# A change to a kernel

A Trainium2 kernel in raw Bass. Each change is traced through the code before it is run; then its result is given, and at the end why.

## The inputs

The reference program's inputs, by name, type and shape:

~~~text
x: float32 [2, 2048, 512]
ctx_1024: float32 [2, 77, 512]
mask_BxSxS2_ik1: int32 [2, 2048, 77]
L0_xattn_gamma: float32 [512]
L0_xattn_beta: float32 [512]
L0_ffn_qw: float32 [512, 512]
L0_ffn_qb: float32 [512]
L0_ffn_kw: float32 [512, 128]
L0_ffn_kb: float32 [128]
L0_ffn_vw: float32 [512, 128]
L0_ffn_vb: float32 [128]
L0_ffn_ow: float32 [512, 512]
L0_ffn_ob: float32 [512]
L0_ffn_gate_w: float32 [512, 8]
L0_ffn_w1: float32 [8, 512, 1024]
L0_ffn_w2: float32 [8, 1024, 512]
L0_ffn_norm1_w: float32 [512]
L0_ffn_norm2_w: float32 [512]
~~~

## The kernel

This version passes the check below. Parts that the changes do not touch are left out, as marked.

~~~python
from contextlib import ExitStack
import concourse.bass as bass
from concourse import mybir
F32 = mybir.dt.float32
F32R = mybir.dt.float32r
I32 = mybir.dt.int32
U32 = mybir.dt.uint32
ALU = mybir.AluOpType
ACT = mybir.ActivationFunctionType
AXX = mybir.AxisListType.X
P = 128
B, S, D = 2, 2048, 512
N = B * S
CT = 77
DK = D // P
H, KV, HD = 16, 4, 32
G = H // KV
CH = 512
TT = CH // P
NC = N // CH
# ... lines 21 to 28 stand in the diff
class Scope:
    taken = set()
# ... lines 31 to 37 left out
    def sb(self, name, shape, dt=F32):
        return self.stack.enter_context(self.nc.sbuf_tensor(f"{self.tag}_{name}", shape, dt))
    def ps(self, name, shape, dt=F32):
        return self.stack.enter_context(self.nc.psum_tensor(f"{self.tag}_{name}", shape, dt))
    def sem(self, name):
        handle = self.stack.enter_context(self.nc.semaphore(f"{self.tag}_{name}"))
        assert handle.num not in self.taken, "too many semaphores"
        self.taken.add(handle.num)
        return handle
# ... lines 47 to 59 left out
def over_rows(ap, rows=P):
    return ap.rearrange("(a n) -> a n", a=1).broadcast_to((rows, ap.shape[0]))
def phase_project(nc, x, ctx, mask, gamma, beta, qw, qb, kw, kb, vw, vb, ob, x1_d, y_d, qh_d, ql_d, kh_d, kl_d, v_d):
# ... lines 63 to 65 left out
    with Scope(nc, "p1") as s:
# ... lines 67 to 86 left out
        x1 = s.sb("x1", [P, TT, D])
# ... lines 88 to 98 left out
        rstd = s.sb("rstd", [P, 3, TT])
        half = s.sb("half", [P, TT])
# ... lines 101 to 127 left out
        x1_st, y_st, qa_st, qb_st, k_st, v_st = (s.sem(n) for n in ("x1_st", "y_st", "qa_st", "qb_st", "k_st", "v_st"))
        gate_sem = s.sem("gate")
        block = s.block()
        def gate(eng):
            eng.sem_inc(gate_sem, 1)
        @block.sync
        def _(sp):
            def load(c):
                sp.dma_start(X[:], x[bass.ds(c, 1)].rearrange("a (t p) d -> p (a t) d", p=P)).then_inc(x_in, 16)
                sp.dma_start(MK[:], mask[bass.ds(c, 1)].rearrange("a (t p) n -> p (a t) n", p=P)).then_inc(mask_in, 16)
            def hold(sem, n):
                sp.wait_ge(sem, n)
                gate(sp)
# ... lines 141 to 230 left out
        def _(act):
# ... lines 232 to 250 left out
            def exps(c, first=False):
# ... lines 252 to 255 left out
                for t in range(TT):
                    nc.scalar.activation(pr[:, t, :], lg[:, t, :], ACT.Exp, bias=nmx[:, t:t + 1],
                                         accum_out=psum_e[:, t:t + 1]).then_inc(pr_made, 1)
# ... lines 259 to 442 left out
        def _(pe):
# ... lines 444 to 517 left out
            with pe.Fori(2, NC) as i:
                chunk(i)
            transposes(NC - 1, y, y_made, y_tr, yl_made)
# ... lines 521 to 527 stand in the diff
    ORDER = [[BASE[kt] + EXTRA[g].get(kt, "") for kt in range(KT)] for g in range(KV)]
# ... lines 529 to 542 left out
    ROUTES, PLACED = 2 * TT + 3, 18
    ZR = 4
    NZ = E * CAP // (P * ZR)
# ... lines 546 to 550 left out
    MULTI = [n for n, tiles in enumerate(GROUPS) if len(tiles) > 1]
    GROUP_OF = {t: n for n, tiles in enumerate(GROUPS) for t in tiles}
    assert len(MULTI) % 2 == 0 and sum("".join(BASE).count(x) for x in "D") == NS
    def added(tile):
# ... lines 555 to 561 left out
    def slots(first, last):
# ... lines 563 to 590 left out
    with Scope(nc, "p2") as s:
        ident = s.sb("ident", [P, P])
        ones = s.sb("ones", [P, P])
        before = s.sb("before", [P, P])
        ow_hi = s.sb("ow_hi", [P, KV, D], F32R)
        ow_lo = s.sb("ow_lo", [P, KV, D], F32R)
        norm_row = s.sb("norm_row", [P, D])
        gw = s.sb("gw", [P, DK, 32])
        fold = s.sb("fold", [P, E])
        iota_e = s.sb("iota_e", [P, E])
        ecap = s.sb("ecap", [P, E])
        KS = s.sb("KS", [98, KV, S], F32R)
        QS = s.sb("QS", [98, KV, G, CH], F32R)
        VS = s.sb("VS", [P, KV, KT, HD])
        PR = s.sb("PR", [P, 6, G, CH])
        PP = s.sb("PP", [P, 2, G, CH])
        mxp = s.sb("mxp", [P, TT * G, S // CH])
        mxv = s.sb("mxv", [P, TT, G])
        mhl = s.sb("mhl", [P, TT, 2, G], F32R)
        mrow = s.sb("mrow", [2 * G, CH], F32R)
# ... lines 611 to 626 stand in the diff
        oh = s.sb("oh", [P, 2, TT, E])
        sel = s.sb("sel", [P, TT, E])
        sigm = s.sb("sigm", [P, TT, 2])
        wsum = s.sb("wsum", [P, TT])
        prefix = s.sb("prefix", [P, TT, E])
        base = s.sb("base", [P, TT + 1, E])
        room = s.sb("room", [P, TT, E])
# ... lines 634 to 641 stand in the diff
        ps_pv = s.ps("ps_pv", [P, CH])
        ps_den = s.ps("ps_den", [P, CH])
        (const_in, ident_made, const_made, owh_made, owl_made, zero_made, zero_st) = (
            s.sem(n) for n in ("const_in", "ident_made", "const_made", "owh_made", "owl_made", "zero_made", "zero_st"))
# ... lines 646 to 648 left out
        a_mm, a_read, mxv_made, mh_made, ml_made = (s.sem(n) for n in ("a_mm", "a_read", "mxv_made", "mh_made", "ml_made"))
        sc_mm, ex_made, add_made, pv_mm, den_mm = (s.sem(n) for n in ("sc_mm", "ex_made", "add_made", "pv_mm", "den_mm"))
# ... lines 651 to 657 stand in the diff
            eng.sem_inc(gate_sem, 1)
        def unit(c, g):
            return KV * c + g
        def per_expert(ap):
            return ap.rearrange("p (a e) -> p a e", a=1).broadcast_to((P, TT, E))
        @block.sync
        def _(sp):
            def hold(sem, n):
                sp.wait_ge(sem, n)
                gate(sp)
            def load(c, g):
                row = c // CB * CB
                heads = slice(G * HD * g, G * HD * (g + 1))
                for part, src in ((0, qh_d), (1, qh_d), (2, ql_d)):
                    sp.dma_start(f32(QS[32 * part:32 * part + 32, g, :, :]),
                                 src[bass.ds(c, 1), heads, :].rearrange("a (j d) q -> d (a j) q", d=HD)).then_inc(q_in[g], 16)
                for part, src in ((0, kh_d), (1, kl_d), (2, kh_d)):
                    sp.dma_start(f32(KS[32 * part:32 * part + 32, g, :]).rearrange("d (n q) -> d n q", n=CB),
                                 src[bass.ds(row, CB), HD * g:HD * (g + 1), :].rearrange("n d q -> d n q")).then_inc(q_in[g], 16)
                sp.dma_start(VS[:, g, :, :].rearrange("p (n t) d -> p n t d", n=CB),
# ... lines 678 to 701 stand in the diff
                    if g == 0 and not first:
                        load_y(c - 1)
                    if first:
                        with sp.Fori(NZ // KV * g, NZ // KV * (g + 1)) as i:
# ... lines 706 to 713 stand in the diff
                        hold(sc_mm, NSC * (unit(c, g) + 1))
                        hold(pv_mm, KT * (unit(c, g) + 1))
                        load(nxt, g)
            load(0, 0)
            ow_raw = PR[:, 0, :, :]
            sp.dma_start(ow_raw, ow.rearrange("(g p) n -> p g n", p=P)).then_inc(const_in, 16)
            sp.dma_start(norm_row[:], over_rows(norm1)).then_inc(const_in, 16)
            sp.wait_ge(dve_const, 1)
            sp.dma_start(gw[:, :, 0:E], gate_w.rearrange("(k p) e -> p k e", p=P)).then_inc(const_in, 16)
            for g in range(1, KV):
                load(0, g)
# ... lines 725 to 758 stand in the diff
                buf = MULTI.index(group) % 2
                if k == 1:
                    m = MULTI.index(group)
                    if m >= 2:
                        pool.wait_ge(den_mm, NS * u + MULTI[m - 2] + 1)
                    elif not first:
                        pool.wait_ge(den_mm, NS * (u - 1) + MULTI[m - 2] + 1)
                    pool.wait_ge(ex_made, NSC * u + G * (tile + 1))
                    nc.gpsimd.tensor_tensor(PP[:, buf, :, :], PR[:, tile_at(u, tile - 1), :, :], PR[:, tile_at(u, tile), :, :], ALU.add).then_inc(add_made, 1)
                else:
                    pool.wait_ge(ex_made, NSC * u + G * (tile + 1))
                    pool.wait_ge(add_made, len(ADDS) * u + n)
                    nc.gpsimd.tensor_tensor(PP[:, buf, :, :], PP[:, buf, :, :], PR[:, tile_at(u, tile), :, :], ALU.add).then_inc(add_made, 1)
# ... lines 772 to 777 left out
            def step(c, k):
                pool.wait_ge(placed, PLACED * c + k)
# ... lines 780 to 785 left out
            def rank(c, read):
# ... lines 787 to 796 left out
                nc.gpsimd.tensor_scalar(room[:], prefix[:], float(CAP), None, ALU.is_lt).then_inc(placed, 1)
                step(c, 9)
                nc.gpsimd.tensor_tensor(prefix[:], prefix[:], per_expert(ecap[:]), ALU.add).then_inc(placed, 1)
                step(c, 10)
                for m, of in enumerate((prefix, room)):
                    nc.gpsimd.tensor_tensor(prod[:, m, :, :, :], oh[:], of[:].rearrange("p (a t) e -> p a t e", a=1).broadcast_to((P, 2, TT, E)), ALU.mult).then_inc(placed, 1)
            def finish(c):
                pool.wait_ge(summed, c + 1)
# ... lines 805 to 820 stand in the diff
            def send(c, ns):
                pool.wait_ge(placed, PLACED * (c + 1))
                gate(pool)
# ... lines 824 to 830 stand in the diff
                    for n in range(len(ADDS)):
                        add(unit(c, g), n, first and g == 0)
# ... lines 833 to 857 left out
        def _(act):
# ... lines 859 to 884 left out
            def squares(c, t, projected):
# ... lines 886 to 892 stand in the diff
                act.wait_ge(exp_made, 2 * c + 1)
# ... lines 894 to 926 left out
        def _(dve):
# ... lines 928 to 930 left out
            def maximum(u, a, at):
                count, bank = at
# ... lines 933 to 943 left out
            def maxima_split(u, at, first=False):
                count, bank = at
# ... lines 946 to 954 left out
            def attend(u):
                dve.wait_ge(inverted, TT * u + TT)
                dve.wait_ge(pvs_made, u + 1)
                nc.vector.tensor_tensor(ps_den[:], pvs[:], ps_den[:], ALU.mult).then_inc(att_made, 1)
# ... lines 959 to 962 left out
            def project_out(c, t, at):
                count, bank = at
# ... lines 965 to 974 stand in the diff
                dve.wait_ge(a_mm, count + 1)
                nc.vector.tensor_copy(srT[:, t, :, :], ps_a[:, bank, :].rearrange("p (k n) -> p k n", k=DK)).then_inc(a_read, 1)
# ... lines 977 to 983 stand in the diff
                if c > 0:
                    dve.wait_ge(placed, PLACED * c)
                nc.vector.tensor_scalar(lgt[:], ps_a[:, bank, 0:TT * E].rearrange("p (t e) -> p t e", t=TT), 17.5, None, ALU.min).then_inc(a_read, 1)
            def top_two(c, read):
                dve.wait_ge(a_read, read)
                gate(dve)
                for t in range(TT):
                    nc.vector.max(top[:, t, :], lgt[:, t, :]).then_inc(route, 1)
            def top_indices(c):
                dve.wait_ge(route, ROUTES * c + TT)
                gate(dve)
                for t in range(TT):
# ... lines 996 to 1005 stand in the diff
            def invert_sigmoids(c):
                dve.wait_ge(exp_made, 2 * c + 2)
                nc.vector.reciprocal(sigm[:], sigm[:]).then_inc(inv_made, 1)
            def invert_sums(c):
                dve.wait_ge(placed, PLACED * c + 2)
                nc.vector.reciprocal(wsum[:], wsum[:]).then_inc(inv_made, 1)
            def ranks_out(c, at):
                count, bank = at
                dve.wait_ge(a_mm, count + 1)
                nc.vector.tensor_copy(rk[:], ps_a[:, bank, 0:2 * TT * E].rearrange("p (m t e) -> p m t e", m=2, t=TT)).then_inc(a_read, 1)
# ... lines 1016 to 1075 left out
            maxima_split(0, (NA + EARLY, (NA + EARLY) % AK), first=True)
            for g in range(KV):
# ... lines 1078 to 1085 stand in the diff
            body(NC - 1, last=True)
            for part in range(TT):
# ... lines 1088 to 1107 left out
        def _(pe):
            def take(at):
                count, bank = at
# ... lines 1111 to 1113 left out
            def score_maxima(g, a, at):
                t, j, kb = a // (G * CB), a // CB % G, a % CB
                bank = take(at)
                nc.tensor.matmul(ps_a[:, bank, :], QS[0:96, g, j, t * P:(t + 1) * P], KS[0:96, g, kb * CH:(kb + 1) * CH],
                                 start=True, stop=True).then_inc(a_mm, 1)
            def maxima_transposed(u, at):
                bank = take(at)
# ... lines 1121 to 1136 left out
            def denominators(u, n):
                tiles = GROUPS[n]
                if len(tiles) > 1:
                    pe.wait_ge(add_made, len(ADDS) * u + added(tiles[-1]))
                    src = PP[:, MULTI.index(n) % 2, :, :]
                else:
                    pe.wait_ge(ex_made, NSC * u + G * (tiles[0] + 1))
                    src = PR[:, tile_at(u, tiles[0]), :, :]
# ... lines 1145 to 1148 left out
            def project_out(c, t, at):
                bank = take(at)
# ... lines 1151 to 1157 left out
            def rows_transposed(c, t, at):
                bank = take(at)
# ... lines 1160 to 1163 left out
            def logits(c, at, rows_read):
                bank = take(at)
                pe.wait_ge(a_read, rows_read)
                for k in range(DK):
                    last = nc.tensor.matmul(ps_a[32 * k:32 * (k + 1), bank, :], gw[:, k, :], srT[:, :, k, :], start=True, stop=True)
                last.then_inc(a_mm, 1)
            def logits_summed(c, at, quarters_read):
# ... lines 1171 to 1177 stand in the diff
                pe.wait_ge(sel_made, c + 1)
                nc.tensor.matmul(ps_a[:, bank, 0:TT * E], before[:], sel[:].rearrange("p t e -> p (t e)"), start=True, stop=True)
                nc.tensor.matmul(ps_a[:, bank, TT * E:2 * TT * E], ones[:], sel[:].rearrange("p t e -> p (t e)"), start=True, stop=True).then_inc(a_mm, 1)
# ... lines 1181 to 1241 left out
            pe.wait_ge(q_in[1], 96)
            for a in range(EARLY):
# ... lines 1244 to 1250 stand in the diff
            body(0, first=True)
            for c in range(1, NC - 1):
# ... lines 1253 to 1260 left out
            for t in range(TT):
                rows_transposed(NC - 1, t, (TAIL + TT + t, (TAIL + TT + t) % AK))
# ... lines 1263 to 1288 stand in the diff
        hh = s.sb("hh", [P, 2, FK, WB * P], F32R)
        hl = s.sb("hl", [P, 2, FK, WB * P], F32R)
        YE = s.sb("YE", [P, 2, D])
        ps_t = s.ps("ps_t", [P, 2, CH])
        ps_h = s.ps("ps_h", [P, HB + 1, CH])
        ps_y = s.ps("ps_y", [P, 2, CH])
        ident_made = s.sem("ident_made")
        w1_in, w2_in, w1h_made, w1l_made, w2h_made, w2l_made = (s.sem(n) for n in ("w1_in", "w2_in", "w1h_made", "w1l_made", "w2h_made", "w2l_made"))
# ... lines 1297 to 1303 stand in the diff
        def hold(eng, sem, n):
# ... lines 1305 to 1311 stand in the diff
        def _(sp):
            def load_block(e, b):
# ... lines 1314 to 1325 stand in the diff
                        hold(sp, w1l_made, DK * (e + 1))
                        load_w1(e + 1)
                    if not last and b == 1:
                        hold(sp, w2l_made, FK * (e + 1))
                        load_w2(e + 1)
            load_w1(0)
# ... lines 1332 to 1360 stand in the diff
                act.wait_ge(w1_in, 16 * e + 16)
                if not (isinstance(e, int) and e == 0):
                    act.wait_ge(h_mm, FK * NB * e)
                for k in range(DK):
                    nc.scalar.activation(w1h[:, k, :], w1_raw[:, k, :], ACT.Copy).then_inc(w1h_made, 1)
            def split_w2(e, ks):
                if 0 in ks:
                    act.wait_ge(w2_in, 16 * e + 16)
# ... lines 1369 to 1411 left out
        def _(dve):
            def split_w1(e):
                for k in range(DK):
                    dve.wait_ge(w1h_made, DK * e + k + 1)
                    nc.vector.tensor_tensor(w1l[:, k, :], w1_raw[:, k, :], f32(w1h[:, k, :]), ALU.subtract).then_inc(w1l_made, 1)
            def split_w2(e, ks):
# ... lines 1418 to 1426 stand in the diff
            def hidden_low(e, b, with_w2=False, last=False):
                n = TILES[b] * P
                m = NB * e + b
                for f in range(FK):
                    dve.wait_ge(hh_made, FK * m + f + 1)
                    nc.vector.tensor_tensor(hl[:, b % 2, f, 0:n], hf[:, f % 2, 0:n], f32(hh[:, b % 2, f, 0:n]), ALU.subtract).then_inc(hl_made, 1)
                    if f in BETWEEN and not last:
# ... lines 1434 to 1460 stand in the diff
        @block.tensor
        def _(pe):
            def transposes(e, b, ks, first=False):
                m = NB * e + b
                if 0 in ks:
                    pe.wait_ge(xe_in[b % 2], 16 * (NB // 2 * e + b // 2) + 16)
                for k in ks:
# ... lines 1468 to 1502 left out
            def body(e, first=False, last=False):
                for b in range(NB):
# ... lines 1505 to 1507 left out
                    elif not first:
                        down(e - 1, NB - 1)
# ... lines 1510 to 1512 left out
            with pe.Fori(1, E - 1) as e:
                body(e)
            body(E - 1, last=True)
            down(E - 1, NB - 1)
# ... lines 1517 to 1591 stand in the diff
            for i in range(2):
# ... lines 1593 to 1645 stand in the diff
def kernel(**inputs):
# ... lines 1647 to 1658 left out
~~~

## The check

Each version is built for the chip and then run in the instruction-level simulator with its race detector on. The run must end, and the outputs must be finite and agree with the reference within bounds. A version can fail by a data race, a semaphore race, a deadlock, NaN or inf, wrong values, a read of memory that it has not written, or a refusal by the build. The simulator fills memory that was never written with NaN and refuses most reads of bytes that still belong to an earlier tile.

## Change 1, to the kernel above

~~~diff
--- before.py
+++ after.py
@@ -21,8 +21,9 @@
 CB = S // CH
 KT = S // P
 E, F = 8, 1024
+TOKEN, EXPERTS, WEIGHTS, DX = D, D + 1, D + 3, D + 16
 CAP = int(1.25 * N * 2 / E)
-KEEP = 1
+PRE = 4
 NEG = -9e15
 LN_EPS = 1e-5
 RMS_EPS = 1e-6
@@ -521,7 +522,7 @@
             for n in range(NM):
                 project(NC - 1, n)
             values_transposed(NC - 1)
-def phase_attend(nc, y_d, qh_d, ql_d, kh_d, kl_d, v_d, ow, norm1, gate_w, src_d, xe_d, slot_d, wt_d):
+def phase_attend(nc, y_d, qh_d, ql_d, kh_d, kl_d, v_d, ow, norm1, gate_w, src_d, xe_d):
     BASE = ["VABBABAB", "AVABAABBAB", "AVABABBAB", "VABBBAABA", "DABBABAAB", "ABBAVVBAB", "BAABBABV", "VAABABBAB",
             "VABAABBAB", "VVAABABBAB", "VAABBABABAV", "DABABBAAB", "ADABBAABB", "ABADABABAB", "ABBABABAVVVM", "BABBAABAD"]
     EXTRA = {0: {11: "O", 13: "O", 15: "O"}, 1: {1: "O", 10: "R", 11: "R", 12: "R", 13: "R"}, 2: {0: "L", 1: "N", 8: "K"}, 3: {}}
@@ -611,16 +612,14 @@
         pvs = s.sb("pvs", [P, CH])
         at_hi = s.sb("at_hi", [P, KV, CH], F32R)
         at_lo = s.sb("at_lo", [P, KV, CH], F32R)
-        SR = s.sb("SR", [P, 2, TT, D])
+        SR = s.sb("SR", [P, 2, TT, DX])
         srT = s.sb("srT", [P, TT, DK, P])
         sq = s.sb("sq", [P, D])
         ss = s.sb("ss", [P, TT])
         sv = s.sb("sv", [P, TT])
         sr_rstd = s.sb("sr_rstd", [P, TT])
         half = s.sb("half", [P, TT])
-        lgq = s.sb("lgq", [P, CH])
         lgt = s.sb("lgt", [P, TT, E])
-        topf = s.sb("topf", [P, TT, 2])
         top = s.sb("top", [P, TT, 8])
         topi = s.sb("topi", [P, TT, 8], U32)
         rk = s.sb("rk", [P, 2, TT, E])
@@ -634,8 +633,10 @@
         prod = s.sb("prod", [P, 2, 2, TT, E])
         chosen = s.sb("chosen", [P, 2, 2, TT])
         far = s.sb("far", [P, 2, TT])
-        place = s.sb("place", [P, 2, 2, TT])
-        places = s.sb("places", [P, 2, 2, TT], I32)
+        place = s.sb("place", [P, 2, TT])
+        places = s.sb("places", [P, 2, TT], I32)
+        number = s.sb("number", [P, 2, TT], I32)
+        token = s.sb("token", [P, TT])
         wt = s.sb("wt", [P, 2, TT])
         ps_a = s.ps("ps_a", [P, AK, CH])
         ps_b = s.ps("ps_b", [P, BK, CH])
@@ -651,7 +652,7 @@
         pvs_made, att_made, ath_made, atl_made = (s.sem(n) for n in ("pvs_made", "att_made", "ath_made", "atl_made"))
         y_in, ss_made, sv_made, rstd_made, sr_made = (s.sem(n) for n in ("y_in", "ss_made", "sv_made", "rstd_made", "sr_made"))
         fold_made, route, sel_made, exp_made, inv_made, placed, summed = (s.sem(n) for n in ("fold_made", "route", "sel_made", "exp_made", "inv_made", "placed", "summed"))
-        src_st, slot_st, wt_st, sent, gate_sem = (s.sem(n) for n in ("src_st", "slot_st", "wt_st", "sent", "gate"))
+        src_st, sent, numbered, gate_sem = (s.sem(n) for n in ("src_st", "sent", "numbered", "gate"))
         dve_const, inverted = s.sem("dve_const"), s.sem("inverted")
         block = s.block()
         def gate(eng):
@@ -678,24 +679,20 @@
                              v_d[bass.ds(row, CB), :, HD * g:HD * (g + 1)].rearrange("n (t p) d -> p n t d", p=P)).then_inc(v_in[g], 16)
             def load_y(c):
                 if c == 0:
-                    sp.wait_ge(zero_st, 16 * NZ)
+                    sp.wait_ge(zero_st, 16 * (NZ + 1))
                 elif c >= 2:
                     sp.wait_ge(sent, 16 * 2 * TT * (c - 1))
                     gate(sp)
                     sp.wait_ge(src_st, 16 * (c - 1))
                 gate(sp)
-                sp.dma_start(SR[:, c % 2], y_d[bass.ds(c, 1)].rearrange("a (t p) d -> p (a t) d", p=P)).then_inc(y_in, 16)
+                sp.dma_start(SR[:, c % 2, :, 0:D], y_d[bass.ds(c, 1)].rearrange("a (t p) d -> p (a t) d", p=P)).then_inc(y_in, 16)
             def maxima_to(g, read):
                 hold(a_read, read)
                 sp.dma_start(f32(QS[96:97, g, :, :]), f32(mrow[0:G, :])).then_inc(m_in, 16)
                 sp.dma_start(f32(QS[97:98, g, :, :]), f32(mrow[G:2 * G, :])).then_inc(m_in, 16)
             def store_src(c):
                 hold(sr_made, TT * c + TT)
-                sp.dma_start(src_d[bass.ds(c, 1)].rearrange("a (t p) d -> p (a t) d", p=P), SR[:, c % 2]).then_inc(src_st, 16)
-            def store_slots(c):
-                hold(placed, PLACED * (c + 1))
-                sp.dma_start(slot_d[bass.ds(c, 1)].rearrange("a p n -> p (a n)"), places[:, 1, :, :].rearrange("p k t -> p (k t)")).then_inc(slot_st, 16)
-                sp.dma_start(wt_d[bass.ds(c, 1)].rearrange("a p n -> p (a n)"), wt[:].rearrange("p k t -> p (k t)")).then_inc(wt_st, 16)
+                sp.dma_start(src_d[c].rearrange("(t p) d -> p t d", p=P), SR[:, c % 2, :, 0:D]).then_inc(src_st, 16)
             def body(c, first=False, last=False):
                 nxt = None if last else (c + 1)
                 for g in range(KV):
@@ -706,8 +703,6 @@
                             sp.dma_start(xe_rows[bass.ds(i, 1)].rearrange("a p n -> p (a n)"), zeros).then_inc(zero_st, 16)
                     if g == 2 and not first:
                         store_src(c - 1)
-                    if g == 3 and not first:
-                        store_slots(c - 1)
                     if not (last and g == KV - 1):
                         maxima_to((g + 1) % KV, m_slot(c, g) + 1)
                     if not last:
@@ -725,34 +720,41 @@
             zeros = SR[:, 0].rearrange("p t d -> p (t d)")
             xe_rows = xe_d.rearrange("(n p r) d -> n p (r d)", p=P, r=ZR)
             maxima_to(0, START)
-            hold(zero_made, 1)
+            hold(zero_made, 3)
+            sp.dma_start(src_d[NC].rearrange("(t p) d -> p t d", p=P), SR[:, 0, :, 0:D]).then_inc(zero_st, 16)
             body(0, first=True)
             for i in range(1, NC - 1):
                 body(i)
             body(NC - 1, last=True)
             load_y(NC - 1)
             store_src(NC - 1)
-            store_slots(NC - 1)
-            for sem in (src_st, slot_st, wt_st, y_in):
+            for sem in (src_st, y_in):
                 sp.wait_ge(sem, 16 * NC)
             sp.wait_ge(sent, 16 * 2 * TT * NC)
-            sp.wait_ge(zero_st, 16 * NZ)
+            sp.wait_ge(zero_st, 16 * (NZ + 1))
         @block.gpsimd
         def _(pool):
             make_identity(nc, pool, ident, ident_made)
             nc.gpsimd.memset(ones[:], 1.0).then_inc(const_made, 1)
             nc.gpsimd.memset(half[:], -0.5).then_inc(const_made, 1)
             nc.gpsimd.memset(base[:, TT, :], 0.0).then_inc(const_made, 1)
+            nc.gpsimd.memset(SR[:, 1, :, D:DX], 0.0).then_inc(const_made, 1)
             for e in range(E):
                 nc.gpsimd.memset(iota_e[:, e:e + 1], float(e)).then_inc(const_made, 1)
                 nc.gpsimd.memset(ecap[:, e:e + 1], float(e * CAP)).then_inc(const_made, 1)
-            pool.wait_ge(const_made, 3 + 2 * E)
+            pool.wait_ge(const_made, 4 + 2 * E)
             nc.gpsimd.affine_select(out=before[:], in_=ones[:], compare_op=ALU.is_gt, fill=0.0, base=0,
                                     pattern=[[1, P]], channel_multiplier=-1).then_inc(const_made, 1)
+            nc.gpsimd.iota(number[:, 0, :], [[P, TT]], base=0, channel_multiplier=1).then_inc(numbered, 1)
+            nc.gpsimd.iota(number[:, 1, :], [[1, ZR]], base=N, channel_multiplier=ZR).then_inc(numbered, 1)
+            pool.wait_ge(numbered, 2)
+            nc.gpsimd.tensor_copy(token[:], number[:, 0, :]).then_inc(numbered, 1)
             nc.gpsimd.tensor_tensor(fold[:], ident[:, 0:E], ident[:, 32:32 + E], ALU.add).then_inc(fold_made, 1)
             for k in range(2, DK):
                 pool.wait_ge(fold_made, k - 1)
                 nc.gpsimd.tensor_tensor(fold[:], fold[:], ident[:, 32 * k:32 * k + E], ALU.add).then_inc(fold_made, 1)
+            pool.wait_ge(zero_made, 2)
+            nc.gpsimd.tensor_copy(SR[:, 0, :, TOKEN], number[:, 1, :]).then_inc(zero_made, 1)
             pool.wait_ge(const_in, 48)
             def add(u, n, first):
                 tile, group, k = ADDS[n]
@@ -805,16 +807,15 @@
                 pool.wait_ge(inv_made, 2 * c + 2)
                 if c > 0:
                     pool.wait_ge(sent, 16 * 2 * TT * c)
-                    pool.wait_ge(slot_st, 16 * c)
-                    pool.wait_ge(wt_st, 16 * c)
                 slot, ok = chosen[:, 0, :, :], chosen[:, 1, :, :]
-                nc.gpsimd.tensor_tensor(place[:, 1, :, :], slot, ok, ALU.mult).then_inc(placed, 1)
                 nc.gpsimd.tensor_tensor(wt[:], sigm[:].rearrange("p t k -> p k t"), ok, ALU.mult).then_inc(placed, 1)
                 nc.gpsimd.tensor_scalar(far[:], ok, -2.0 * E * CAP, 2.0 * E * CAP, ALU.mult, ALU.add).then_inc(placed, 1)
+                nc.gpsimd.tensor_scalar(SR[:, c % 2, :, TOKEN], token[:], float(CH * c), None, ALU.add).then_inc(placed, 1)
+                step(c, 13)
+                nc.gpsimd.tensor_tensor(SR[:, c % 2, :, WEIGHTS:WEIGHTS + 2].rearrange("p t k -> p k t"), wt[:],
+                                        wsum[:].rearrange("p (a t) -> p a t", a=1).broadcast_to((P, 2, TT)), ALU.mult).then_inc(placed, 1)
                 step(c, 14)
-                nc.gpsimd.tensor_tensor(wt[:], wt[:], wsum[:].rearrange("p (a t) -> p a t", a=1).broadcast_to((P, 2, TT)), ALU.mult).then_inc(placed, 1)
-                step(c, 15)
-                nc.gpsimd.tensor_tensor(place[:, 0, :, :], slot, far[:], ALU.add).then_inc(placed, 1)
+                nc.gpsimd.tensor_tensor(place[:], slot, far[:], ALU.add).then_inc(placed, 1)
                 step(c, 17)
                 gate(pool)
                 nc.gpsimd.tensor_copy(places[:], place[:]).then_inc(placed, 1)
@@ -824,7 +825,7 @@
                 for n in ns:
                     k, t = n // TT, n % TT
                     nc.gpsimd.indirect_dma_start(
-                        out=xe_d, out_offset=bass.IndirectOffsetOnAxis(ap=places[:, 0, k, t:t + 1].bitcast(U32), axis=0),
+                        out=xe_d, out_offset=bass.IndirectOffsetOnAxis(ap=places[:, k, t:t + 1].bitcast(U32), axis=0),
                         in_=SR[:, c % 2, t, :], in_offset=None, bounds_check=E * CAP - 1, oob_is_err=False).then_inc(sent, 16)
             def body(c, first=False):
                 for g in range(KV):
@@ -886,7 +887,7 @@
                 act.wait_ge(a_read, projected)
                 if t > 0:
                     act.wait_ge(ss_made, TT * c + t)
-                nc.scalar.activation(sq[:], SR[:, c % 2, t, :], ACT.Square, accum_out=ss[:, t:t + 1]).then_inc(ss_made, 1)
+                nc.scalar.activation(sq[:], SR[:, c % 2, t, 0:D], ACT.Square, accum_out=ss[:, t:t + 1]).then_inc(ss_made, 1)
             def sigmoid_exp(c):
                 act.wait_ge(route, ROUTES * c + TT)
                 nc.scalar.activation(sigm[:], top[:, :, 0:2], ACT.Exp, scale=-1.0).then_inc(exp_made, 1)
@@ -965,10 +966,10 @@
                 dve.wait_ge(a_mm, count + 1)
                 if t == 0:
                     dve.wait_ge(y_in, 16 * c + 16)
-                nc.vector.tensor_tensor(SR[:, c % 2, t, :], ps_a[:, bank, :], SR[:, c % 2, t, :], ALU.add).then_inc(a_read, 1)
+                nc.vector.tensor_tensor(SR[:, c % 2, t, 0:D], ps_a[:, bank, :], SR[:, c % 2, t, 0:D], ALU.add).then_inc(a_read, 1)
             def scale(c, t):
                 dve.wait_ge(rstd_made, c + 1)
-                nc.vector.scalar_tensor_tensor(SR[:, c % 2, t, :], SR[:, c % 2, t, :], sr_rstd[:, t:t + 1], norm_row[:],
+                nc.vector.scalar_tensor_tensor(SR[:, c % 2, t, 0:D], SR[:, c % 2, t, 0:D], sr_rstd[:, t:t + 1], norm_row[:],
                                                ALU.mult, ALU.mult).then_inc(sr_made, 1)
             def rows_out(c, t, at):
                 count, bank = at
@@ -977,7 +978,7 @@
             def quarters_out(c, at):
                 count, bank = at
                 dve.wait_ge(a_mm, count + 1)
-                nc.vector.tensor_copy(lgq[:], ps_a[:, bank, :]).then_inc(a_read, 1)
+                nc.vector.tensor_copy(sq[:], ps_a[:, bank, :]).then_inc(a_read, 1)
             def logits_out(c, at):
                 count, bank = at
                 dve.wait_ge(a_mm, count + 1)
@@ -996,10 +997,11 @@
                     nc.vector.max_index(topi[:, t, :], top[:, t, :], lgt[:, t, :]).then_inc(route, 1)
             def one_hot(c):
                 dve.wait_ge(route, ROUTES * c + 2 * TT)
-                nc.vector.tensor_copy(topf[:], topi[:, :, 0:2]).then_inc(route, 1)
+                experts = SR[:, c % 2, :, EXPERTS:EXPERTS + 2]
+                nc.vector.tensor_copy(experts, topi[:, :, 0:2]).then_inc(route, 1)
                 dve.wait_ge(route, ROUTES * c + 2 * TT + 1)
                 for k in range(2):
-                    nc.vector.tensor_tensor(oh[:, k, :, :], topf[:, :, k:k + 1].broadcast_to((P, TT, E)), per_expert(iota_e[:]), ALU.is_equal).then_inc(route, 1)
+                    nc.vector.tensor_tensor(oh[:, k, :, :], experts[:, :, k:k + 1].broadcast_to((P, TT, E)), per_expert(iota_e[:]), ALU.is_equal).then_inc(route, 1)
             def select(c):
                 dve.wait_ge(route, ROUTES * (c + 1))
                 nc.vector.tensor_tensor(sel[:], oh[:, 0, :, :], oh[:, 1, :, :], ALU.add).then_inc(sel_made, 1)
@@ -1078,8 +1080,10 @@
                 dve.wait_ge(owh_made, g + 1)
                 nc.vector.tensor_tensor(ow_lo[:, g, :], ow_raw[:, g, :], f32(ow_hi[:, g, :]), ALU.subtract).then_inc(owl_made, 1)
             nc.vector.memset(SR[:, 0], 0.0).then_inc(zero_made, 1)
+            dve.wait_ge(zero_made, 1)
+            nc.vector.memset(SR[:, 0, :, EXPERTS:EXPERTS + 2], -1.0).then_inc(zero_made, 1)
             dve.wait_ge(dve_const, 2)
-            dve.wait_ge(const_made, 4 + 2 * E)
+            dve.wait_ge(const_made, 5 + 2 * E)
             body(0, first=True)
             for c in range(1, NC - 1):
                 body(c)
@@ -1171,7 +1175,7 @@
                 bank = take(at)
                 pe.wait_ge(a_read, quarters_read)
                 for t in range(TT):
-                    last = nc.tensor.matmul(ps_a[:, bank, t * E:(t + 1) * E], lgq[:, t * P:(t + 1) * P], fold[:], start=True, stop=True)
+                    last = nc.tensor.matmul(ps_a[:, bank, t * E:(t + 1) * E], sq[:, t * P:(t + 1) * P], fold[:], start=True, stop=True)
                 last.then_inc(a_mm, 1)
             def ranks(c, at):
                 bank = take(at)
@@ -1244,7 +1248,7 @@
                 score_maxima(1, a, (NA + a, (NA + a) % AK))
             pe.wait_ge(ident_made, 2)
             maxima_transposed(0, (NA + EARLY, (NA + EARLY) % AK))
-            pe.wait_ge(const_made, 4 + 2 * E)
+            pe.wait_ge(const_made, 5 + 2 * E)
             pe.wait_ge(dve_const, 2)
             pe.wait_ge(fold_made, DK - 1)
             pe.wait_ge(owl_made, KV)
@@ -1263,26 +1267,29 @@
             logits(NC - 1, (TAIL + 2 * TT, (TAIL + 2 * TT) % AK), TAIL + 2 * TT)
             logits_summed(NC - 1, (TAIL + 2 * TT + 1, (TAIL + 2 * TT + 1) % AK), TAIL + 2 * TT + 1)
             ranks(NC - 1, (TAIL + 2 * TT + 2, (TAIL + 2 * TT + 2) % AK))
-def phase_experts(nc, xe_d, w1, w2, ye_d, kept, src_d, x1_d, slot_d, wt_d, norm2):
+def phase_experts(nc, xe_d, w1, w2, kept, src_rows, x1_d, norm2):
     TILES = [3, 3, 2, 2]
     NB = len(TILES)
     WB = max(TILES)
     FK = F // P
     BETWEEN = {3: (0, 1), 5: (2, 3)}
     W2_SPLIT = {0: (0, 1), 1: (2, 3), 2: (4, 5), 4: (6, 7)}
-    HB = 3
+    HB, META = 3, 4
     FIRST = [sum(TILES[:b]) for b in range(NB)]
     NT = sum(TILES)
     assert NT * P == CAP and NB % 2 == 0
     with Scope(nc, "p3") as s:
         ident = s.sb("ident", [P, P])
-        w1_raw = s.sb("w1_raw", [P, DK, F])
-        w2_raw = s.sb("w2_raw", [P, FK, D])
+        w1_raw = kept.x1[:, 0:2].rearrange("p c t d -> p (c t d)").rearrange("p (k f) -> p k f", k=DK)
+        w2_raw = kept.x1[:, 2:4].rearrange("p c t d -> p (c t) d")
         w1h = s.sb("w1h", [P, DK, F], F32R)
         w1l = s.sb("w1l", [P, DK, F], F32R)
         w2h = s.sb("w2h", [P, FK, D], F32R)
         w2l = s.sb("w2l", [P, FK, D], F32R)
-        XE = s.sb("XE", [P, 2, WB, D])
+        XE = s.sb("XE", [P, 2, WB, DX])
+        token = s.sb("token", [P, NB, WB], I32)
+        share = s.sb("share", [P, NB, 2, WB])
+        weight = s.sb("weight", [P, NB, WB])
         xTh = s.sb("xTh", [P, 2, DK, WB * P], F32R)
         xTl = s.sb("xTl", [P, 2, DK, WB * P], F32R)
         hf = s.sb("hf", [P, 2, WB * P])
@@ -1297,7 +1304,7 @@
         xe_in = [s.sem("xe_in0"), s.sem("xe_in1")]
         x_tr, xh_made, xl_made, h_mm, hf_made, hh_made, hl_made, y_mm, y_out = (
             s.sem(n) for n in ("x_tr", "xh_made", "xl_made", "h_mm", "hf_made", "hh_made", "hl_made", "y_mm", "y_out"))
-        y_st = [s.sem("y_st0"), s.sem("y_st1")]
+        meta_made, y_added = s.sem("meta_made"), s.sem("y_added")
         kept_in = s.sem("kept_in")
         gate_sem = s.sem("gate")
         block = s.block()
@@ -1305,7 +1312,6 @@
             eng.wait_ge(sem, n)
             eng.sem_inc(gate_sem, 1)
         xe_v = xe_d.rearrange("(e t p) d -> e p t d", p=P, t=NT)
-        ye_v = ye_d.rearrange("(e t p) d -> e p t d", p=P, t=NT)
         w1_v = w1.rearrange("e (k p) f -> e p k f", p=P)
         w2_v = w2.rearrange("e (k p) d -> e p k d", p=P)
         @block.sync
@@ -1314,12 +1320,13 @@
                 sp.dma_start(XE[:, b % 2, 0:TILES[b], :],
                              xe_v[bass.ds(e, 1), :, FIRST[b]:FIRST[b] + TILES[b], :].rearrange("a p t d -> p (a t) d")).then_inc(xe_in[b % 2], 16)
             def load_w1(e):
-                sp.dma_start(w1_raw[:], w1_v[bass.ds(e, 1)].rearrange("a p k f -> p (a k) f")).then_inc(w1_in, 16)
+                sp.dma_start(w1_raw, w1_v[bass.ds(e, 1)].rearrange("a p k f -> p (a k) f")).then_inc(w1_in, 16)
             def load_w2(e):
-                sp.dma_start(w2_raw[:], w2_v[bass.ds(e, 1)].rearrange("a p k f -> p (a k) f")).then_inc(w2_in, 16)
+                sp.dma_start(w2_raw, w2_v[bass.ds(e, 1)].rearrange("a p k f -> p (a k) f")).then_inc(w2_in, 16)
             def body(e, last=False):
                 for b in range(NB):
                     if b < NB - 2 or not last:
+                        sp.wait_ge(meta_made, META * (NB * e + b + 1))
                         hold(sp, x_tr, DK * (NB * e + b + 1))
                         load_block(e + (b + 2) // NB, (b + 2) % NB)
                     if not last and b == 0:
@@ -1332,29 +1339,31 @@
             load_block(0, 0)
             load_block(0, 1)
             load_w2(0)
-            with sp.Fori(0, E - 1) as e:
+            for e in range(E - 1):
                 body(e)
-            sp.dma_start(kept.slots[:].rearrange("p c k t -> p c (k t)"), slot_d.rearrange("c p n -> p c n")).then_inc(kept_in, 16)
-            sp.dma_start(kept.wts[:].rearrange("p c k t -> p c (k t)"), wt_d.rearrange("c p n -> p c n")).then_inc(kept_in, 16)
             sp.dma_start(kept.norm_row[:], over_rows(norm2)).then_inc(kept_in, 16)
             body(E - 1, last=True)
-            for c in range(KEEP):
-                sp.dma_start(kept.src[:, c, :, :], src_d[c].rearrange("(t p) d -> p t d", p=P)).then_inc(kept_in, 16)
+            hold(sp, w1l_made, DK * E)
+            hold(sp, w2l_made, FK * E)
+            for c in range(PRE):
                 sp.dma_start(kept.x1[:, c, :, :], x1_d[c].rearrange("(t p) d -> p t d", p=P)).then_inc(kept_in, 16)
-            sp.wait_ge(kept_in, 16 * (3 + 2 * KEEP))
+            sp.wait_ge(kept_in, 16 * (1 + PRE))
         @block.gpsimd
         def _(pool):
             make_identity(nc, pool, ident, ident_made)
-            def store(e, b, t):
-                n = FIRST[b] + t
-                hold(pool, y_out, NT * e + n + 1)
-                pool.dma_start(ye_v[bass.ds(e, 1), :, n:n + 1, :].rearrange("a p t d -> p (a t d)"), YE[:, n % 2, :]).then_inc(y_st[n % 2], 16)
-            with pool.Fori(0, E) as e:
+            def add_rows(e, b, t):
+                n = NT * e + FIRST[b] + t
+                pool.wait_ge(meta_made, META * (NB * e + b + 1))
+                if n > 0:
+                    pool.wait_ge(y_added, 16 * n)
+                hold(pool, y_out, n + 1)
+                nc.gpsimd.indirect_dma_start(out=src_rows, out_offset=bass.IndirectOffsetOnAxis(ap=token[:, b, t:t + 1].bitcast(U32), axis=0),
+                                             in_=YE[:, n % 2, :], in_offset=None, compute_op=ALU.add).then_inc(y_added, 16)
+            for e in range(E):
                 for b in range(NB):
                     for t in range(TILES[b]):
-                        store(e, b, t)
-            for i in range(2):
-                pool.wait_ge(y_st[i], 16 * E * NT // 2)
+                        add_rows(e, b, t)
+            pool.wait_ge(y_added, 16 * E * NT)
         @block.scalar
         def _(act):
             def split_w1(e):
@@ -1418,9 +1427,24 @@
                 for k in ks:
                     dve.wait_ge(w2h_made, FK * e + k + 1)
                     nc.vector.tensor_tensor(w2l[:, k, :], w2_raw[:, k, :], f32(w2h[:, k, :]), ALU.subtract).then_inc(w2l_made, 1)
+            def meta(e, b):
+                n = TILES[b]
+                m = NB * e + b
+                rows = XE[:, b % 2, 0:n, :]
+                dve.wait_ge(xe_in[b % 2], 16 * (NB // 2 * e + b // 2) + 16)
+                if m >= NB:
+                    dve.wait_ge(y_added, 16 * (NT * (e - 1) + FIRST[b] + TILES[b]))
+                nc.vector.tensor_copy(token[:, b, 0:n], rows[:, :, TOKEN]).then_inc(meta_made, 1)
+                for k in range(2):
+                    nc.vector.scalar_tensor_tensor(share[:, b, k, 0:n], rows[:, :, EXPERTS + k], float(e), rows[:, :, WEIGHTS + k],
+                                                   ALU.is_equal, ALU.mult).then_inc(meta_made, 1)
+                dve.wait_ge(meta_made, META * m + 3)
+                nc.vector.tensor_tensor(weight[:, b, 0:n], share[:, b, 0, 0:n], share[:, b, 1, 0:n], ALU.add).then_inc(meta_made, 1)
             def rows_low(e, b, ks):
                 n = TILES[b] * P
                 m = NB * e + b
+                if 0 in ks:
+                    meta(e, b)
                 for k in ks:
                     dve.wait_ge(xh_made, DK * m + k + 1)
                     nc.vector.tensor_tensor(xTl[:, b % 2, k, 0:n], ps_t[:, k % 2, 0:n], f32(xTh[:, b % 2, k, 0:n]), ALU.subtract).then_inc(xl_made, 1)
@@ -1434,27 +1458,28 @@
                         rows_low(e + (b + 1) // NB, (b + 1) % NB, BETWEEN[f])
                     if with_w2 and f in W2_SPLIT:
                         split_w2(e, W2_SPLIT[f])
-            def rows_out(e, b, first=False):
+            def rows_out(e, b):
                 for t in range(TILES[b]):
                     n = FIRST[b] + t
                     dve.wait_ge(y_mm, NT * e + n + 1)
-                    if not first or n >= 2:
-                        dve.wait_ge(y_st[n % 2], 16 * (NT // 2 * e + n // 2))
-                    nc.vector.tensor_copy(YE[:, n % 2, :], ps_y[:, n % 2, :]).then_inc(y_out, 1)
+                    if NT * e + n >= 2:
+                        dve.wait_ge(y_added, 16 * (NT * e + n - 1))
+                    dve.wait_ge(meta_made, META * (NB * e + b + 1))
+                    nc.vector.tensor_scalar(YE[:, n % 2, :], ps_y[:, n % 2, :], weight[:, b, t:t + 1], None, ALU.mult).then_inc(y_out, 1)
             def body(e, first=False, last=False):
                 for b in range(NB):
                     hidden_low(e, b, b == 1 and not first, last and b == NB - 1)
                     if b == NB - 1 and not last:
                         split_w1(e + 1)
                     if b > 0:
-                        rows_out(e, b - 1, first and b == 1)
+                        rows_out(e, b - 1)
                     elif not first:
                         rows_out(e - 1, NB - 1)
             split_w1(0)
             rows_low(0, 0, range(DK))
             split_w2(0, range(FK))
             body(0, first=True)
-            with dve.Fori(1, E - 1) as e:
+            for e in range(1, E - 1):
                 body(e)
             body(E - 1, last=True)
             rows_out(E - 1, NB - 1)
@@ -1517,75 +1542,55 @@
 class Kept:
     def __init__(self, s):
         self.norm_row = s.sb("norm_row", [P, D])
-        self.slots = s.sb("slots", [P, NC, 2, TT], I32)
-        self.wts = s.sb("wts", [P, NC, 2, TT])
-        self.src = s.sb("src", [P, KEEP, TT, D])
-        self.x1 = s.sb("x1", [P, KEEP, TT, D])
-def phase_combine(nc, kept, ye_d, src_d, x1_d, out):
-    YB = 3
-    norm_row, slots, wts = kept.norm_row, kept.slots, kept.wts
+        self.x1 = s.sb("x1", [P, PRE, TT, D])
+def phase_combine(nc, kept, src_d, x1_d, out):
+    norm_row = kept.norm_row
     with Scope(nc, "p4") as s:
         half = s.sb("half", [P, TT])
-        SR = s.sb("SR", [P, 2, TT, D])
-        X1 = s.sb("X1", [P, 2, TT, D])
-        YG = s.sb("YG", [P, YB, TT, 2, D])
+        SR = s.sb("SR", [P, NC, TT, D])
+        X1 = s.sb("X1", [P, NC - PRE, TT, D])
         OUT = s.sb("OUT", [P, 2, TT, D])
         sq = s.sb("sq", [P, D])
-        ss = s.sb("ss", [P, 2, TT])
-        sv = s.sb("sv", [P, 2, TT])
-        rstd = s.sb("rstd", [P, 2, TT])
+        ss = s.sb("ss", [P, NC, TT])
+        sv = s.sb("sv", [P, NC, TT])
+        rstd = s.sb("rstd", [P, NC, TT])
         half_made = s.sem("half_made")
-        sr_in = [s.sem("sr_in0"), s.sem("sr_in1")]
-        x1_in = [s.sem("x1_in0"), s.sem("x1_in1")]
-        yg_in = [s.sem(f"yg_in{i}") for i in range(YB)]
+        sr_in = [s.sem(f"sr_in{c}") for c in range(NC)]
+        x1_in = [s.sem(f"x1_in{c}") for c in range(NC - PRE)]
         out_st = [s.sem("out_st0"), s.sem("out_st1")]
-        add0, add1, ss_made, sv_made, rs_made, n_made, o_made = (s.sem(n) for n in ("add0", "add1", "ss_made", "sv_made", "rs_made", "n_made", "o_made"))
+        ss_made, sv_made, rs_made, n_made, o_made = (s.sem(n) for n in ("ss_made", "sv_made", "rs_made", "n_made", "o_made"))
         block = s.block()
-        def src_rows(c):
-            return kept.src[:, c] if c < KEEP else SR[:, (c - KEEP) % 2]
         def x1_rows(c):
-            return kept.x1[:, c] if c < KEEP else X1[:, (c - KEEP) % 2]
+            return kept.x1[:, c] if c < PRE else X1[:, c - PRE]
         @block.sync
         def _(sp):
-            for c in range(KEEP, NC):
-                i = (c - KEEP) % 2
-                if c >= KEEP + 2:
-                    sp.wait_ge(o_made, TT * (c - 1))
-                sp.dma_start(SR[:, i, :, :], src_d[c].rearrange("(t p) d -> p t d", p=P)).then_inc(sr_in[i], 16)
-                sp.dma_start(X1[:, i, :, :], x1_d[c].rearrange("(t p) d -> p t d", p=P)).then_inc(x1_in[i], 16)
+            def load(c):
+                sp.dma_start(SR[:, c, :, :], src_d[c].rearrange("(t p) d -> p t d", p=P)).then_inc(sr_in[c], 16)
+            for c in range(PRE):
+                load(c)
+            for c in range(PRE, NC):
+                load(c)
+                sp.dma_start(X1[:, c - PRE, :, :], x1_d[c].rearrange("(t p) d -> p t d", p=P)).then_inc(x1_in[c - PRE], 16)
         @block.gpsimd
         def _(pool):
             nc.gpsimd.memset(half[:], -0.5).then_inc(half_made, 1)
             pool.wait_ge(half_made, 1)
-            def fetch(c):
-                if c >= YB:
-                    pool.wait_ge(add1, TT * (c - YB + 1))
-                for t in range(TT):
-                    for k in range(2):
-                        nc.gpsimd.indirect_dma_start(out=YG[:, c % YB, t, k, :], out_offset=None, in_=ye_d,
-                                                     in_offset=bass.IndirectOffsetOnAxis(ap=slots[:, c, k, t:t + 1].bitcast(U32), axis=0)).then_inc(yg_in[c % YB], 16)
-            for c in range(YB - 1):
-                fetch(c)
             for c in range(NC):
-                i = c % 2
-                if c + YB - 1 < NC:
-                    fetch(c + YB - 1)
                 pool.wait_ge(ss_made, TT * c + TT)
-                nc.gpsimd.tensor_scalar(sv[:, i, :], ss[:, i, :], 1.0 / D, RMS_EPS, ALU.mult, ALU.add).then_inc(sv_made, 1)
+                nc.gpsimd.tensor_scalar(sv[:, c, :], ss[:, c, :], 1.0 / D, RMS_EPS, ALU.mult, ALU.add).then_inc(sv_made, 1)
                 pool.wait_ge(sv_made, c + 1)
-                nc.gpsimd.tensor_tensor(rstd[:, i, :], sv[:, i, :], half[:], ALU.pow).then_inc(rs_made, 1)
+                nc.gpsimd.tensor_tensor(rstd[:, c, :], sv[:, c, :], half[:], ALU.pow).then_inc(rs_made, 1)
         @block.scalar
         def _(act):
             def store(c):
-                i = c % 2
                 act.wait_ge(o_made, TT * c + TT)
-                act.dma_start(out[c].rearrange("(t p) d -> p t d", p=P), OUT[:, i, :, :]).then_inc(out_st[i], 16)
+                act.dma_start(out[c].rearrange("(t p) d -> p t d", p=P), OUT[:, c % 2, :, :]).then_inc(out_st[c % 2], 16)
             for c in range(NC):
-                for t in range(TT):
-                    act.wait_ge(add1, TT * c + t + 1)
+                act.wait_ge(sr_in[c], 16)
+                for t in range(TT):
                     if c + t > 0:
                         act.wait_ge(ss_made, TT * c + t)
-                    nc.scalar.activation(sq[:], src_rows(c)[:, t, :], ACT.Square, accum_out=ss[:, c % 2, t:t + 1]).then_inc(ss_made, 1)
+                    nc.scalar.activation(sq[:], SR[:, c, t, :], ACT.Square, accum_out=ss[:, c, t:t + 1]).then_inc(ss_made, 1)
                 if c > 0:
                     store(c - 1)
             store(NC - 1)
@@ -1593,53 +1598,39 @@
                 act.wait_ge(out_st[i], 16 * NC // 2)
         @block.vector
         def _(dve):
-            def add(c):
-                rows = src_rows(c)
-                if c >= KEEP:
-                    dve.wait_ge(sr_in[(c - KEEP) % 2], 16 * ((c - KEEP) // 2 + 1))
-                dve.wait_ge(yg_in[c % YB], 16 * 2 * TT * (c // YB + 1))
-                for k, added in ((0, add0), (1, add1)):
-                    for t in range(TT):
-                        if k == 1:
-                            dve.wait_ge(add0, TT * c + t + 1)
-                        nc.vector.scalar_tensor_tensor(rows[:, t, :], YG[:, c % YB, t, k, :], wts[:, c, k, t:t + 1], rows[:, t, :],
-                                                       ALU.mult, ALU.add).then_inc(added, 1)
-            def finish(c):
+            for c in range(NC):
                 i = c % 2
+                dve.wait_ge(sr_in[c], 16)
                 dve.wait_ge(rs_made, c + 1)
-                if c >= KEEP:
-                    dve.wait_ge(x1_in[(c - KEEP) % 2], 16 * ((c - KEEP) // 2 + 1))
                 if c >= 2:
                     dve.wait_ge(out_st[i], 16 * (c // 2))
                 for t in range(TT):
-                    nc.vector.scalar_tensor_tensor(OUT[:, i, t, :], src_rows(c)[:, t, :], rstd[:, i, t:t + 1], norm_row[:],
+                    nc.vector.scalar_tensor_tensor(OUT[:, i, t, :], SR[:, c, t, :], rstd[:, c, t:t + 1], norm_row[:],
                                                    ALU.mult, ALU.mult).then_inc(n_made, 1)
+                if c >= PRE:
+                    dve.wait_ge(x1_in[c - PRE], 16)
                 for t in range(TT):
                     dve.wait_ge(n_made, TT * c + t + 1)
                     nc.vector.tensor_tensor(OUT[:, i, t, :], OUT[:, i, t, :], x1_rows(c)[:, t, :], ALU.add).then_inc(o_made, 1)
-            add(0)
-            for c in range(NC):
-                if c + 1 < NC:
-                    add(c + 1)
-                finish(c)
 def build_layer(nc, x, ctx_1024, mask, gamma, beta, qw, qb, kw, kb, vw, vb, ow, ob, gate_w, w1, w2, norm1, norm2, out):
     Scope.taken.clear()
     def scratch(name, shape, dt=F32):
         return nc.dram_tensor(name, shape, dt, kind="Internal").ap()
-    x1_d, y_d, src_d = (scratch(n, (NC, CH, D)) for n in ("x1_d", "y_d", "src_d"))
+    x1_d, y_d = (scratch(n, (NC, CH, D)) for n in ("x1_d", "y_d"))
+    src_rows = scratch("src_d", (N + CH, D))
+    src_d = src_rows.rearrange("(n q) d -> n q d", q=CH)
     qh_d, ql_d = scratch("qh_d", (NC, D, CH)), scratch("ql_d", (NC, D, CH))
     kh_d, kl_d, v_d = scratch("kh_d", (NC, P, CH)), scratch("kl_d", (NC, P, CH)), scratch("v_d", (NC, CH, P))
-    xe_d, ye_d = scratch("xe_d", (E * CAP, D)), scratch("ye_d", (E * CAP, D))
-    slot_d, wt_d = scratch("slot_d", (NC, P, 2 * TT), I32), scratch("wt_d", (NC, P, 2 * TT))
+    xe_d = scratch("xe_d", (E * CAP, DX))
     def chunks(ap):
         return ap.rearrange("b (n q) d -> (b n) q d", q=CH)
     phase_project(nc, chunks(x), ctx_1024, chunks(mask), gamma, beta, qw, qb, kw, kb, vw, vb, ob,
                   x1_d, y_d, qh_d, ql_d, kh_d, kl_d, v_d)
-    phase_attend(nc, y_d, qh_d, ql_d, kh_d, kl_d, v_d, ow, norm1, gate_w, src_d, xe_d, slot_d, wt_d)
+    phase_attend(nc, y_d, qh_d, ql_d, kh_d, kl_d, v_d, ow, norm1, gate_w, src_d, xe_d)
     with Scope(nc, "kept") as s:
         kept = Kept(s)
-        phase_experts(nc, xe_d, w1, w2, ye_d, kept, src_d, x1_d, slot_d, wt_d, norm2)
-        phase_combine(nc, kept, ye_d, src_d, x1_d, chunks(out))
+        phase_experts(nc, xe_d, w1, w2, kept, src_rows, x1_d, norm2)
+        phase_combine(nc, kept, src_d, x1_d, chunks(out))
 INPUTS = ["x", "ctx_1024", "mask_BxSxS2_ik1", "L0_xattn_gamma", "L0_xattn_beta", "L0_ffn_qw", "L0_ffn_qb", "L0_ffn_kw",
           "L0_ffn_kb", "L0_ffn_vw", "L0_ffn_vb", "L0_ffn_ow", "L0_ffn_ob", "L0_ffn_gate_w", "L0_ffn_w1", "L0_ffn_w2",
           "L0_ffn_norm1_w", "L0_ffn_norm2_w"]
~~~

### Trace

1. Hunks in order.
- Constants: TOKEN=512, EXPERTS=513, WEIGHTS=515, DX=528, PRE=4.
- phase_attend loses `slot_d`, `wt_d`. `SR` widens to DX. `lgq` and `topf` go. `place` and `places` shrink. `number`, `token` and `numbered` are new.
- SP: `zero_st` target NZ+1, `load_y` and `store_src` slice 0:D, `store_slots` removed, `hold(zero_made, 3)`, a zero store to `src_d[NC]`.
- Pool: memset of `SR[:, 1, :, D:DX]`, two iotas, `token`, TOKEN fill. `finish` writes token and weights into `SR`.
- ACT and DVE slice 0:D. `quarters_out` writes `sq`. `one_hot` writes EXPERTS. A -1 memset is added and the DVE and PE `const_made` waits become 5+2E.
- PE: `logits_summed` reads `sq`.
- phase_experts: raw weights alias `kept.x1`, `XE` widens, new `meta`, scatter-add `add_rows`, weighted `rows_out`, two `Fori` loops unrolled.
- phase_combine: no gather, one buffer per chunk. build_layer: `src_rows` has N+CH rows, `xe_d` is DX wide.

2. Counts. CAP=1280, NC=8, TT=4, NT=10, NZ=10240/512=20. `zeros` holds 4·528 elements and `xe_rows` holds ZR·528, so they agree. `const_made` gets 4 memsets, 16 more, then the select: 21 = 5+2E. `finish` had six `placed` increments and still has six (wt, far, TOKEN, WEIGHTS, place, places), numbered 13 to 18, so PLACED=18 holds. Can the WEIGHTS product read `wt` early? `step(c, 13)` is met once `wt` lands. `step(c, 14)` covers `far`, and `step(c, 17)` covers `place`. No gap remains there.

3. `zero_made` has three increments: DVE memset, DVE -1 memset after `dve.wait_ge(zero_made, 1)`, Pool copy after `pool.wait_ge(zero_made, 2)`. The chain is strict, so 3 has one meaning. Can Pool stall on DVE in a cycle? DVE before its memset waits on `owh_made`, `a_mm` and ACT work. Pool has already issued `ident`, the constants and `fold`. PE's waits before `body(0, first=True)` need none of Pool's work past that point, and no printed wait closes a cycle. `number[:, 1, :]` is read after `pool.wait_ge(numbered, 2)`.

4. Is `token` complete before `finish` reads it? The copy raises `numbered` to 3 and no printed line waits for 3. The next instruction, the first `fold` add, raises `fold_made`, and Pool waits `fold_made >= 1` right after. Each core works in order on its own partitions, and `finish(0)` reads the same partitions much later. The Trainium skill, GPSIMD Engine Reference, puts the hazard in reads of partitions that another core wrote, and says an instruction completes when all eight cores have finished. This read has only an indirect order.

5. The zero image in `SR[:, 0]`. The 21 DMAs read it. `load_y(0)` waits `zero_st >= 336`, and `project_out` waits `y_in`, so `one_hot(0)` and `finish(0)` overwrite the tail columns only after that. Columns 517..527 are zero in buffer 0 from the DVE memset and in buffer 1 from the Pool memset, so `send` reads no unwritten byte. For c=2, `load_y` waits `sent >= 128`, which is all of chunk 0's sends, before `one_hot(2)` can reuse buffer 0. `finish(c)` keeps `sent >= 128c`. `send` waits `placed >= 18(c+1)`. The EXPERTS columns reach it through `route`, `oh`, `sel_made`, `a_mm`, `a_read` and `placed`.

6. Removed waits. `slot_st` and `wt_st` guarded `places` and `wt` against `store_slots`, which is gone. The other reader of `places` is `send`, guarded by `sent`.

7. `sq` has two writers now. ACT `squares(c, t)` leads to `ss_made`, `rstd_made`, `sr_made`, the transposes, `logits`, then `quarters_out(c)`, so DVE writes after ACT. Can `squares(c+1, 0)` overwrite `sq` while `logits_summed(c)` reads it? It waits `a_read >= projected`. The schedule puts "L" at g=2 and the next "O" at g=0 of the following body. `project_out(c+1, 0)` on DVE waits `a_mm >= count+1`, a later PE count than `logits_summed(c)`, and matmuls complete in program order. The shape [128, 512] equals that of `lgq`. This closes on the `a_mm` wait.

8. Empty expert slots carry token N+4p+r, from 4096 to 4607, inside 4608 rows, and expert -1, so their weight is 0. `xe_d` row i holds pattern i mod 512. One tile covers 128 consecutive rows, so its indices are distinct. Real tokens are below 4096 and appear once per expert. The Trainium skill, DMA: Bandwidth & Descriptors, requires unique indices within one scatter, a wait between accumulating DMAs on the same bytes, and GpSimd as the issuer of an accumulate. `pool.wait_ge(y_added, 16 * n)` leaves one DMA in flight, so 16, 32, …, 1280 each have one meaning. The spare rows were zeroed by the `src_d[NC]` store, so no NaN is added into.

9. `meta(e, b)` waits `xe_in`, raises 4 increments, and waits 4m+3 before the sum. `load_block` now waits `meta_made >= 4(m+1)` as well as `x_tr`, so `XE` is not refilled early. For reuse, `meta(1, 0)` waits `y_added >= 48`. It is issued in `hidden_low(0, 3)`, after `rows_out(0, 0)` and `rows_out(0, 1)`, so rows 0..2 are produced. `meta(1, 3)` needs 160, issued in `hidden_low(1, 2)` after `rows_out(0, 3)`. No cycle forms. `weight[:, b]` is rewritten after adds that followed its readers. `share[:, b]` is rewritten after DVE waited on `meta_made` in `rows_out`.

10. `YE` reuse. Row 2 waits `y_added >= 16` (add 0), and row 79 waits 16·78 (add 77, same parity). NT is even, so local and global parity agree.

11. Aliasing. `kept.x1[:, 0:2]` is 4096 floats = 4×1024, and `[:, 2:4]` is [8, 512]. The x1 loads wait `w1l_made >= 32` and `w2l_made >= 64`. Each low split follows its high split, so both readers are finished. `kept_in` gets 5 DMAs and the wait is 80.

12. Space. Phase 3: `kept` goes from about 18.5 to 34 KiB while 32 KiB of raw buffers go, a net fall. Phase 4: 34+64+32+16+2 is about 148 KiB. Phase 2 loses the 2048 bytes of `lgq` and gains 512 in `SR`. Semaphores: phase 2 loses 1, phase 3 is even, phase 4 goes from 17 to 20, a net gain of 2. The total against the limit rests on lines left out.

13. Phase 4. `sr_in[c]` and `x1_in` each take one DMA. `OUT` reuse waits `out_st >= 16(c//2)`, and `store(c-2)` is issued without needing chunk c's DVE work. `kept.x1` and `src_d` cross the phase boundary after the `kept_in` and `y_added` final waits.

14. Operands. `float(e)` and `NT * e + n >= 2` need Python integers, which the unrolled loops give. The fp32 to I32 copy is exact below 2^24. `rows_out` has one PSUM input and an SBUF pointer scalar. The `src_d` store moves 2 KiB runs. The sum becomes src plus weighted expert rows, as before, and dropped tokens are never sent.

15. No certain fault appears. The riskiest new access is the read of `token` in `finish`, ordered through `pool.wait_ge(fold_made, k - 1)` after the later `fold` add. Next is the scatter-add into `src_rows`, closed by `pool.wait_ge(y_added, 16 * n)`. The forecast is a pass, with a data race on `token` as the likeliest failure otherwise.

Verdict before the run: it passes the check (chance of passing: 62 in 100).

### Result

The version passed the check.

## Why change 1 passed

A near version read memory that it had not written, or went out of bounds:

~~~text
RuntimeError: Attempt to read data for sbuf tensor p2_SR (id: 68) accessed memory that's partially uninitialized
~~~

From that version to this one:

~~~diff
--- before.py
+++ after.py
@@ -739,8 +739,9 @@
             nc.gpsimd.memset(half[:], -0.5).then_inc(const_made, 1)
             nc.gpsimd.memset(base[:, TT, :], 0.0).then_inc(const_made, 1)
+            nc.gpsimd.memset(SR[:, 1, :, D:DX], 0.0).then_inc(const_made, 1)
             for e in range(E):
                 nc.gpsimd.memset(iota_e[:, e:e + 1], float(e)).then_inc(const_made, 1)
                 nc.gpsimd.memset(ecap[:, e:e + 1], float(e * CAP)).then_inc(const_made, 1)
-            pool.wait_ge(const_made, 3 + 2 * E)
+            pool.wait_ge(const_made, 4 + 2 * E)
             nc.gpsimd.affine_select(out=before[:], in_=ones[:], compare_op=ALU.is_gt, fill=0.0, base=0,
                                     pattern=[[1, P]], channel_multiplier=-1).then_inc(const_made, 1)
@@ -1083,5 +1084,5 @@
             nc.vector.memset(SR[:, 0, :, EXPERTS:EXPERTS + 2], -1.0).then_inc(zero_made, 1)
             dve.wait_ge(dve_const, 2)
-            dve.wait_ge(const_made, 4 + 2 * E)
+            dve.wait_ge(const_made, 5 + 2 * E)
             body(0, first=True)
             for c in range(1, NC - 1):
@@ -1248,5 +1249,5 @@
             pe.wait_ge(ident_made, 2)
             maxima_transposed(0, (NA + EARLY, (NA + EARLY) % AK))
-            pe.wait_ge(const_made, 4 + 2 * E)
+            pe.wait_ge(const_made, 5 + 2 * E)
             pe.wait_ge(dve_const, 2)
             pe.wait_ge(fold_made, DK - 1)
~~~

The change widens `SR` from D=512 to DX=528 columns, and `send` reads whole rows: `in_=SR[:, c % 2, t, :]`. `load_y` fills only `0:D`. `finish` writes TOKEN (512) and WEIGHTS (515, 516), and `one_hot` writes EXPERTS (513, 514). Columns 517 to 527, eleven per row, have no writer inside the loop.

For buffer 0, `nc.vector.memset(SR[:, 0], 0.0)` covers them. For buffer 1, the only printed writer is `nc.gpsimd.memset(SR[:, 1, :, D:DX], 0.0)`. It increments `const_made`, and Pool waits `const_made >= 4 + 2 * E` (20) long before chunk 1 is sent.

The near version lacks that memset. Its message reports a read of `p2_SR` that is "partially uninitialized". The message names no instruction; the read is likely chunk 1's first `send`. The rule comes from the check and the message: every SBUF byte a DMA's read covers must have been written, even if no later compute uses it. The kernel before the change was protected because `SR` was D wide and `load_y` filled the whole buffer.

No printed compute line of phase_experts reads those columns, so the stale bytes would likely not reach the output on a chip (not run). The simulator pass settles nothing about the chip.

The trace in hindsight. Step 5 decided it: columns 517..527 are zeroed in both buffers before `send` reads them, which is the line the near version lacked. Step 1 miscounted: phase_experts unrolls three `Fori` loops (on SP, Pool and DVE), not two, which did not bear on the result. Steps 4 and 15 left the `token` read open; the race detector reported nothing there. Step 7 guessed the meaning of "L" and "O" from left-out lines. Step 3's absence of a cycle, step 9's order (which needs PE's left-out `down`) and step 12's semaphore limit also rested on left-out lines. The run settles these for the simulator and the build. Step 14 did not examine the legality of the iotas or the U32 copy into `SR`; the build accepted them.

To carry over. When a change widens a double-buffered tile and narrows its load to a slice, list each column that a whole-row DMA reads and find its writer in each buffer separately, padding columns included.
